# A change to a kernel

A Trainium2 kernel in raw Bass. Each change is traced through the code before it is run; then its result is given, and at the end why.

## The inputs

The reference program's inputs, by name, type and shape:

~~~text
L0_attn_x: float32 [4, 512, 128]
L0_attn_g1: float32 [128]
L0_attn_b1: float32 [128]
L0_attn_Wqkv_a: float32 [128, 384]
L0_attn_bqkv_a: float32 [384]
L0_attn_Wp_a: float32 [128, 128]
L0_attn_bp_a: float32 [128]
L0_attn_Wqkv_s: float32 [128, 384]
L0_attn_bqkv_s: float32 [384]
L0_attn_Wo_s: float32 [128, 128]
L0_attn_bo_s: float32 [128]
L0_attn_Wo: float32 [128, 128]
L0_attn_bo: float32 [128]
L0_attn_gm: float32 [128]
L0_attn_bm: float32 [128]
L0_attn_W1: float32 [128, 512]
L0_attn_b1m: float32 [512]
L0_attn_W2: float32 [512, 128]
L0_attn_b2m: float32 [128]
L0_ffn_attn_norm_w: float32 [128]
L0_ffn_ffn_norm_w: float32 [128]
L0_ffn_qkv_w: float32 [128, 1536]
L0_ffn_qkv_b: float32 [1536]
L0_ffn_proj_w: float32 [1024, 128]
L0_ffn_proj_b: float32 [128]
L0_ffn_attn_sink: float32 [16]
L0_ffn_gate_w: float32 [128, 32]
L0_ffn_gate_b: float32 [32]
L0_ffn_W_up: float32 [32, 128, 256]
L0_ffn_W_down: float32 [32, 128, 128]
~~~

## The kernel

This version passes the check below. Parts that the changes do not touch are left out, as marked.

~~~python
from contextlib import ExitStack
import concourse.bass as bass
from concourse import mybir
F32 = mybir.dt.float32
BF16 = mybir.dt.bfloat16
F16 = mybir.dt.float16
I32 = mybir.dt.int32
U32 = mybir.dt.uint32
ALU = mybir.AluOpType
ACT = mybir.ActivationFunctionType
AX = mybir.AxisListType
P = 128
D = 128
NB, SEQ = 4, 512
BPS = SEQ // P
NBLK = NB * BPS
EPS = 1e-5
HEADS, KVH, DH = 16, 4, 64
QCH = HEADS // 2
NCH = QCH + KVH // 2
VW = DH + 1
PAIRS = HEADS // 2
NE, TOPK, DFF = 32, 4, 128
# ... lines 24 to 48 left out
CONST_BF = {"ident": (0, P), "before": (P, 2 * P), "ones": (2 * P, 3 * P),
# ... lines 50 to 55 left out
    def link(ins):
        count[0] += 1
        ins.then_inc(sem, 1)
        eng.wait_ge(sem, count[0])
    link.count = count
    return link
def setup(nc, g, w, S):
    with ExitStack() as ctx:
        row = ctx.enter_context(nc.sbuf_tensor("rows_1", [1, NROW], F32))
        qkb = ctx.enter_context(nc.sbuf_tensor("qk_bias_row", [1, 2, NCH, P], F32))
# ... lines 66 to 70 left out
        turned = S("setup_turned")
# ... lines 72 to 74 left out
        def halves(t):
            half = KVH * DH
            return [(t[:, 0:4, 0:DH], 0), (t[:, 0:4, DH:P], half), (t[:, 4:8, 0:DH], 2 * half),
                    (t[:, 4:8, DH:P], 3 * half)]
        loads = [(g.const[:, :], w["const"]), (masks[:, :], w["const_bf"]),
                 (g.x[:, :, :], w["L0_attn_x"].rearrange("b (n p) d -> p (b n) d", p=P)),
                 (g.w_qk[:, QCH:NCH, :], w["L0_ffn_qkv_w"][:, HEADS * DH:(HEADS + KVH) * DH].rearrange("d (c e) -> d c e", e=P)),
                 (g.w_v[:, :], w["L0_ffn_qkv_w"][:, (HEADS + KVH) * DH:]),
                 (g.gate[:, :], w["L0_ffn_gate_w"])]
        for dst, at in halves(g.w_qk):
            loads.append((dst, w["L0_ffn_qkv_w"][:, at:at + 4 * DH].rearrange("d (c e) -> d c e", e=DH)))
        qb = w["L0_ffn_qkv_b"].rearrange("(o n) -> o n", o=1)
        for dst, at in halves(qkb[:, 0]):
            loads.append((dst, qb[:, at:at + 4 * DH].rearrange("d (c e) -> d c e", e=DH)))
        loads.append((qkb[:, 0, QCH:NCH, :], qb[:, HEADS * DH:(HEADS + KVH) * DH].rearrange("d (c e) -> d c e", e=P)))
        pw = w["L0_ffn_proj_w"]
        for dst, at in ((g.w_proj[0:DH, 0:4, :], 0), (g.w_proj[DH:P, 0:4, :], 256),
                        (g.w_proj[0:DH, 4:8, :], 512), (g.w_proj[DH:P, 4:8, :], 768)):
            loads.append((dst, pw[at:at + 256, :].rearrange("(c e) d -> e c d", e=DH)))
# ... lines 94 to 96 left out
        rowload("bv", w["L0_ffn_qkv_b"][(HEADS + KVH) * DH:])
# ... lines 98 to 112 left out
        for half in range(2):
            e0, e1 = half * NE // 2, (half + 1) * NE // 2
# ... lines 115 to 118 left out
        with nc.Block() as block:
# ... lines 120 to 131 left out
            def _(dve):
                dve.wait_ge(loaded, total)
                link = chained(dve, turned)
                link(dve.tensor_copy(g.const_bf[:, :], masks[:, :]))
                link(dve.tensor_scalar(g.w_qk[:, 0:QCH, :], g.w_qk[:, 0:QCH, :], DH ** -0.5, None, ALU.mult))
                link(dve.tensor_scalar(qkb[:, 0, 0:QCH, :], qkb[:, 0, 0:QCH, :], DH ** -0.5, None, ALU.mult))
                for dst, src in ((g.w_rot, g.w_qk[:, :, :]), (qkb[:, 1], qkb[:, 0])):
                    d = (dst[:, :, :] if dst is g.w_rot else dst).rearrange("p c (e t) -> p c e t", t=2)
# ... lines 140 to 145 left out
                for half in range(2):
                    for up in range(2):
                        link(dve.tensor_copy(row[:, a + 8 * up + half:a + 8 * up + 8:2],
                                             sink[:, 8 * up + 4 * half:8 * up + 4 * half + 4]))
                dve.wait_ge(spread, 1)
                dve.tensor_copy(g.qk_bias[:, :], banks[0][:, 0:2 * NCH]).then_inc(kept, 1)
# ... lines 152 to 158 left out
            def _(pe):
                pe.wait_ge(loaded, total)
                pe.wait_ge(made, 1)
                pe.wait_ge(turned, 13)
                for v in range(2):
                    for c in range(NCH):
                        pe.matmul(banks[0][:, v * NCH + c:v * NCH + c + 1], qkb[:, v, c, :], one[:, 0:1], start=True, stop=True)
# ... lines 166 to 169 left out
def normalise(nc, g, S, tag, src, out, plus=None):
    st = g.stat
    with ExitStack():
        roots, v_ready, rooted = S(f"{tag}_norm_chain"), S(f"{tag}_norm_var"), S(f"{tag}_norm_sqrt")
        with nc.Block() as block:
            @block.vector
            def _(dve):
# ... lines 177 to 183 left out
                link(dve.tensor_copy(st.mean[:, :], st.mv[:, :, 0]))
# ... lines 185 to 196 left out
                rsqrt(st.rr[:, :], st.v2[:, :], 2)
                link(dve.tensor_tensor(st.rr[:, :], st.rr[:, :], st.r[:, :], ALU.mult))
                for i in range(NBLK if out is not None else 0):
                    last = dve.tensor_scalar(out[:, i, :], src[:, i, :], st.mean[:, i:i + 1], st.r[:, i:i + 1],
                                             ALU.subtract, ALU.mult)
                if out is not None:
                    link(last)
                if plus is not None:
                    link(dve.tensor_tensor(out[:, :, :], out[:, :, :],
                                           plus.unsqueeze(1).broadcast_to([P, NBLK, D]), ALU.add))
# ... lines 207 to 212 left out
def sink_attention(nc, g, S, tag):
    with ExitStack() as ctx:
        def sb(name, shape, dt=F32):
            return ctx.enter_context(nc.sbuf_tensor(f"{tag}_{name}", shape, dt))
        hn = sb("hn", [P, BPS, D])
        hT = sb("hT", [P, SEQ])
        qT = sb("qT", [P, QCH, SEQ])
        kz = sb("kz", [P, KVH, SEQ])
        rope_a = sb("rope_a", [P, 2, SEQ])
        rope_b = sb("rope_b", [P, 2, SEQ])
        v = sb("v", [P, BPS, KVH, VW])
        probs = sb("probs", [P, 2, 2, 2 * P])
        v_high = sb("v_high", [P, BPS, KVH, VW], F16)
        v_low = sb("v_low", [P, BPS, KVH, VW], F16)
# ... lines 227 to 230 left out
        den = sb("den", [P, 2, 4])
        y = sb("y", [P, 2, HEADS, DH])
        yT = sb("yT", [P, QCH, P])
        scores = g.bank[0:3]
        turned = g.bank[3:5]
        av = g.bank[5:7]
        misc = g.bank[7]
        c = g.c
        ident, ident_bf = c.ident, c.ident_bf
        NP = BPS * PAIRS
        KCH = NCH - QCH
        ORDER = list(range(QCH, NCH)) + list(range(QCH))
        NR = NCH + KCH
        def adds_through(k):
            return k + 1 + min(k + 1, KCH)
        normed, hT_turned, hT_ready = S(tag + "_normed"), S(tag + "_hT_turned"), S(tag + "_hT")
        qk_made, roped_parts, roped = S(tag + "_qk"), S(tag + "_rope_parts"), S(tag + "_roped")
        v_made, v_ready = S(tag + "_v_made"), S(tag + "_v")
        scored, maxed, probed = S(tag + "_scored"), S(tag + "_maxed"), S(tag + "_probs")
        v_rounded, v_parted = S(tag + "_v_rounded"), S(tag + "_v_parted")
        p_turned, p_rounded, p_parted = S(tag + "_p_turned"), S(tag + "_p_rounded"), S(tag + "_p_parted")
# ... lines 252 to 295 stand in the diff
                        dve.wait_ge(scored, b * NP + n + 1)
                        w = keys(blk)
                        at = neg[:, blk, 4 * k + half:4 * k + 4:2]
                        link(dve.tensor_reduce(at, scores[n % 3][:, 0:2 * w].rearrange("p (h k) -> p h k", h=2),
                                               AX.X, ALU.max, negate=True))
                        dve.tensor_tensor(at, at, g.neg_sink[:, 4 * k + half:4 * k + 4:2], ALU.min).then_inc(maxed, 1)
                        if half:
                            dve.wait_ge(maxed, b * NP + n + 1)
                            dve.tensor_tensor(sinks[:, blk, 4 * k:4 * k + 4], neg[:, blk, 4 * k:4 * k + 4],
                                              g.neg_sink[:, 4 * k:4 * k + 4], ALU.subtract).then_inc(sink_sum, 1)
                    def part_probs(n):
                        m = 2 * keys(n // PAIRS)
                        dve.wait_ge(p_rounded, b * NP + n + 1)
                        dve.tensor_tensor(p_low[:, n % 2, 0:m // P, :], turned[n % 2][:, 0:m].rearrange("p (j q) -> p j q", q=P),
                                          p_high[:, n % 2, 0:m // P, :], ALU.subtract).then_inc(p_parted, 1)
                    def heads_out(m):
                        blk, k = divmod(m, PAIRS // 2)
                        dve.wait_ge(mixed, b * NP + 2 * m + 2)
                        dve.wait_ge(sinks_exp, b * NP // 2 + m + 1)
                        if k == 0 and blk >= 2:
                            dve.wait_ge(y_turned, b * 2 * BPS + 2 * (blk - 2) + 2)
                        a4 = av[m % 2][:, 0:4 * VW].rearrange("p (h e) -> p h e", e=VW)
                        d = den[:, m % 2, :]
                        link(dve.tensor_tensor(d, a4[:, :, DH], sinks[:, blk, 4 * k:4 * k + 4], ALU.add))
# ... lines 320 to 345 stand in the diff
                            pool.tensor_tensor(qT[:, k - KCH, :], rope_a[:, k % 2, :], rope_b[:, k % 2, :], ALU.add).then_inc(roped, 1)
                            if k == KCH:
                                pool.wait_ge(roped, b * NR + 2 * KCH + 1)
                            continue
                        for half in range(2):
                            lo = half * DH
# ... lines 352 to 364 stand in the diff
                        act.wait_ge(maxed, b * NP + n + 1)
                        if n >= 2:
                            act.wait_ge(p_turned, b * NP + n - 1)
                        w = keys(blk)
                        for h in range(2):
                            col = 4 * k + half + 2 * h
                            last = act.activation(probs[:, n % 2, h, 0:w], scores[n % 3][:, h * w:(h + 1) * w], ACT.Exp,
                                                  bias=neg[:, blk, col:col + 1])
                        last.then_inc(probed, 1)
                        if half:
                            act.wait_ge(sink_sum, b * NP // 2 + n // 2 + 1)
                            at = sinks[:, blk, 4 * k:4 * k + 4]
                            act.activation(at, at, ACT.Exp).then_inc(sinks_exp, 1)
                    def round_probs(n):
                        blk = n // PAIRS
                        act.wait_ge(p_turned, b * NP + n + 1)
                        if n >= 2:
                            act.wait_ge(mixed, b * NP + n - 1)
# ... lines 383 to 431 stand in the diff
                        pe.matmul(bank[:, 0:2 * w], ident_bf, mask, start=True, stop=False)
                        kv = 2 * (k >= 2) + half
                        for h in range(2):
                            last = pe.matmul(bank[:, h * w:(h + 1) * w], qT[:, 2 * k + h, blk * P:(blk + 1) * P],
                                             kz[:, kv, (blk + 1) * P - w:(blk + 1) * P], start=False, stop=h == 1)
                        last.then_inc(scored, 1)
                    def turn(n):
                        blk = n // PAIRS
                        pe.wait_ge(probed, b * NP + n + 1)
                        if n >= 2:
                            pe.wait_ge(p_parted, b * NP + n - 1)
                        nk = keys(blk) // P
                        for h in range(2):
                            for j in range(nk):
                                at = (h * nk + j) * P
                                last = pe.transpose(turned[n % 2][:, at:at + P], probs[:, n % 2, h, j * P:(j + 1) * P], ident)
                        last.then_inc(p_turned, 1)
                    def mix(n):
                        blk, pr = divmod(n, PAIRS)
# ... lines 451 to 456 stand in the diff
                        kv = 2 * (k >= 2) + half
                        for h in range(2):
                            q = 2 * h + half
                            for j in range(nk):
                                at = (slice(None), blk - nk + 1 + j, kv, slice(None))
                                for i, (p, vv) in enumerate(((p_high, v_low), (p_low, v_high), (p_high, v_high))):
# ... lines 463 to 501 stand in the diff
        def sb(name, shape, dt=F32):
            return ctx.enter_context(nc.sbuf_tensor(f"{tag}_{name}", shape, dt))
        hn = sb("rms_rows", [P, NBLK, D])
        hT = sb("rms_T", [P, NBLK * P])
        logit = sb("logits", [P, NBLK, NE])
        top = sb("top", [P, NBLK, 8])
        at8 = sb("top_at", [P, NBLK, 8], U32)
        at = sb("top_at_f", [P, NBLK, 8])
        picked = sb("picked", [P, TOPK, NBLK, NE])
        any16 = sb("picked_any", [P, NBLK, NE], BF16)
        any_a = sb("picked_a", [P, NBLK, NE])
        any_b = sb("picked_b", [P, NBLK, NE])
        e4 = sb("top_exp", [P, NBLK, TOPK])
        esum = sb("top_sum", [P, NBLK])
        count = sb("count", [P, NE, NBLK])
        upto = sb("count_upto", [P, NE, NBLK])
        slot_of = sb("slot_of", [P, NBLK, NE])
        work = sb("work", [P, NBLK, NE])
        ntile_i = sb("ntile_i", [P, NE], I32)
        ntile = sb("ntile", [P, NE])
        tile_end = sb("tile_end", [P, NE])
# ... lines 523 to 533 left out
        rows_ready, rows_out, turned, hT_ready = (S(tag + "_r_" + n) for n in ("rows", "rows_out", "turned", "hT"))
# ... lines 535 to 537 left out
        with nc.Block() as block:
            @block.scalar
            def _(act):
                for i in range(NBLK):
                    if i:
                        act.wait_ge(squared, i)
                    act.activation(square[:, :], g.u[:, i, :], ACT.Square, accum_out=g.stat.v2[:, i:i + 1]).then_inc(squared, 1)
                act.wait_ge(chain, 1)
                act.activation(g.stat.s[:, :], g.stat.v[:, :], ACT.Sqrt).then_inc(rooted, 1)
                for q in range(4):
                    act.wait_ge(turned, q + 1)
                    act.activation(hT[:, q * 512:(q + 1) * 512], g.bank[q][:, :], ACT.Copy, scale=c.col("ffn_w")).then_inc(hT_ready, 1)
# ... lines 550 to 552 left out
            def _(sp):
                for q in range(4):
                    sp.wait_ge(rows_ready, q + 1)
                    sp.dma_start(g.rows_dram.rearrange("(i p) d -> p i d", p=P)[:, 4 * q:4 * q + 4, :],
                                 hn[:, 4 * q:4 * q + 4, :]).then_inc(rows_out, 16)
                sp.wait_ge(rows_out, 64)
            @block.tensor
            def _(pe):
                for q in range(4):
                    pe.wait_ge(rows_ready, q + 1)
                    for j in range(4):
                        last = pe.transpose(g.bank[q][:, j * P:(j + 1) * P], hn[:, 4 * q + j, :], c.ident)
                    last.then_inc(turned, 1)
                for i in range(NBLK):
                    if i % 4 == 0:
                        pe.wait_ge(hT_ready, i // 4 + 1)
                    last = pe.matmul(g.bank[4][:, i * NE:(i + 1) * NE], hT[:, i * P:(i + 1) * P], g.gate[:, :], start=True, stop=True)
# ... lines 570 to 579 left out
                pe.matmul(g.bank[0][0:1, 0:P], owner[:, :], c.ident, start=True, stop=True).then_inc(owner_row, 1)
            @block.vector
            def _(dve):
                link = chained(dve, chain)
                st = g.stat
# ... lines 585 to 593 left out
                for i in range(NBLK):
                    last = dve.tensor_scalar(hn[:, i, :], g.u[:, i, :], st.r[:, i:i + 1], None, ALU.mult)
# ... lines 596 to 598 left out
                link(dve.tensor_tensor(logit[:, :, :], g.bank[4][:, :].rearrange("p (i e) -> p i e", e=NE),
                                       c.row("gate_b").unsqueeze(1).broadcast_to([P, NBLK, NE]), ALU.add))
# ... lines 601 to 606 left out
                dve.tensor_tensor(e4[:, :, :], top[:, :, 0:TOPK], top[:, :, 0:1].broadcast_to([P, NBLK, TOPK]), ALU.subtract).then_inc(exped, 1)
                link(dve.tensor_copy(at[:, :, :], at8[:, :, :]))
                iota = c.f("iota_e").unsqueeze(1).broadcast_to([P, NBLK, NE])
                for k in range(TOPK):
                    last = dve.tensor_tensor(picked[:, k], iota, at[:, :, k:k + 1].broadcast_to([P, NBLK, NE]), ALU.is_equal)
# ... lines 612 to 619 left out
                link(dve.tensor_tensor(r.weight[:, :].rearrange("p (i k) -> p i k", k=TOPK), e4[:, :, :],
                                       esum[:, :].unsqueeze(2).broadcast_to([P, NBLK, TOPK]), ALU.mult))
# ... lines 622 to 628 left out
                link(dve.tensor_tensor_scan(tile_end[:, :], c.f("iota_t")[:, 1:2].broadcast_to([P, NE]), ntile[:, :], 0.0, ALU.mult, ALU.add))
                link(dve.tensor_tensor(base[:, :], tile_end[:, :], ntile[:, :], ALU.subtract))
                link(dve.tensor_scalar(base[:, :], base[:, :], float(P), None, ALU.mult))
                link(dve.tensor_tensor(flat(upto), flat(upto), flat(count), ALU.subtract))
# ... lines 633 to 635 left out
                link(dve.tensor_tensor(slot_of[:, :, :], slot_of[:, :, :], base[:, :].unsqueeze(1).broadcast_to([P, NBLK, NE]), ALU.add))
# ... lines 637 to 658 left out
def experts(nc, g, S, tag, before):
# ... lines 660 to 664 left out
    with ExitStack() as ctx:
# ... lines 666 to 680 left out
        acted, a_turned, a_ready, downed, y_ready = (S(tag + "_e_" + n) for n in ("acted", "a_turned", "a", "downed", "y"))
        def over_steps(eng, step):
            for s in range(DEPTH + U):
                step(s, s % U, s // U, lambda k, s=s: s - k >= 0)
            with eng.Fori(1, TURNS) as t:
# ... lines 686 to 689 left out
        with nc.Block() as block:
            @block.gpsimd
            def _(pool):
                def gathers(t, first):
                    for q in range(2):
# ... lines 695 to 697 left out
                        pool.tensor_copy(idx[:, 4 * q:4 * q + 4], r.token[:, bass.DynSlice(t * U + 4 * q, 4)]).then_inc(idx_ready, 1)
# ... lines 699 to 702 left out
                        for j in range(4 * q, 4 * q + 4):
                            pool.indirect_dma_start(out=rows[:, j, :], out_offset=None, in_=g.rows_dram,
                                                    in_offset=bass.IndirectOffsetOnAxis(ap=idx[:, j:j + 1], axis=0)).then_inc(gathered[j], 16)
# ... lines 706 to 710 left out
            def _(pe):
                def step(s, r8, q, on):
# ... lines 713 to 716 left out
                    if on(0):
# ... lines 718 to 720 left out
                        pe.transpose(b_rows[r8 % 2][:, 0:P], rows[:, r8, :], c.ident).then_inc(x_turned, 1)
# ... lines 722 to 727 left out
                    if on(2):
# ... lines 729 to 731 left out
                        pe.transpose(b_act[r8 % 2][:, 0:P], act_rows[:, r8 % 2, :], c.ident).then_inc(a_turned, 1)
                    if on(3):
                        pe.wait_ge(a_ready, s - 2)
                        if not (isinstance(s, int) and s < 5):
                            pe.wait_ge(y_ready, s - 4)
# ... lines 737 to 740 left out
            def _(act):
                def step(s, r8, q, on):
                    if on(0):
# ... lines 744 to 746 left out
                        act.activation(rowsT[:, r8 % 2, :], b_rows[r8 % 2][:, 0:P], ACT.Copy, scale=c.col("ffn_w")).then_inc(x_ready, 1)
# ... lines 748 to 754 left out
            def _(dve):
                def step(s, r8, q, on):
# ... lines 757 to 767 left out
                    if on(3):
# ... lines 769 to 771 left out
                        dve.tensor_copy(y[:, (r8 - 3) % U, :], b_y[(r8 - 3) % 2][:, 0:D]).then_inc(y_ready, 1)
                over_steps(dve, step)
            @block.sync
            def _(sp):
                with sp.Fori(0, TILES // U) as t:
                    for j in range(U):
                        sp.wait_ge(y_ready, t * U + j + 1)
                        sp.dma_start(g.y_dram[bass.DynSlice((t * U + j) * P, P), :], y[:, j, :]).then_inc(stored[j], 16)
                for j in range(U):
                    sp.wait_ge(stored[j], TILES // U * 16)
def combine(nc, g, S, tag, before):
    r = g.routing
    with ExitStack() as ctx:
        def sb(name, shape, dt=F32):
            return ctx.enter_context(nc.sbuf_tensor(f"{tag}_{name}", shape, dt))
        BLKS = 2
# ... lines 788 to 793 left out
        idx_ready, added, started = (S(tag + "_c_" + n) for n in ("idx", "added", "started"))
        fetched = [S(f"{tag}_c_fetched{j}") for j in range(N)]
        with nc.Block() as block:
            @block.gpsimd
            def _(pool):
                def turn(t, first):
                    for q in range(BLKS):
                        if not first:
                            pool.wait_ge(added, t * N - N + TOPK * (q + 1))
                        pool.tensor_copy(idx[:, TOPK * q:TOPK * (q + 1)], r.slot[:, bass.DynSlice(t * N + TOPK * q, TOPK)]).then_inc(idx_ready, 1)
                        pool.wait_ge(idx_ready, t * 2 * BLKS + 2 * q + 2)
                        pool.tensor_tensor(fence[:, :], fence[:, :], fence[:, :], ALU.add).then_inc(idx_ready, 1)
                        for j in range(TOPK * q, TOPK * (q + 1)):
                            pool.indirect_dma_start(out=rows[:, j, :], out_offset=None, in_=g.y_dram,
                                                    in_offset=bass.IndirectOffsetOnAxis(ap=idx[:, j:j + 1], axis=0)).then_inc(fetched[j], 16)
# ... lines 809 to 813 left out
            def _(dve):
# ... lines 815 to 817 left out
                with dve.Fori(0, NBLK // BLKS) as t:
                    for j in range(N):
                        dve.wait_ge(fetched[j], t * 16 + 16 + fetched_before)
                        at = g.x[:, bass.DynSlice(t * BLKS + j // TOPK, 1), :].rearrange("p o d -> p (o d)")
                        dve.scalar_tensor_tensor(at, rows[:, j, :], r.weight[:, bass.DynSlice(t * N + j, 1)], at, ALU.mult, ALU.add).then_inc(added, 1)
                        dve.wait_ge(added, t * N + j + 1)
def setup_attention(nc, g, w, S):
    with ExitStack() as ctx:
        wa = ctx.enter_context(nc.sbuf_tensor("l_wqkv_a", [P, 3 * D], F32))
        ws = ctx.enter_context(nc.sbuf_tensor("l_wqkv_s", [P, 3 * D], F32))
        rows = ctx.enter_context(nc.sbuf_tensor("l_bias_rows", [1, 4, D], F32))
# ... lines 829 to 834 left out
        for k, (name, at) in enumerate((("L0_attn_bqkv_a", 0), ("L0_attn_bqkv_a", D), ("L0_attn_bqkv_s", 0), ("L0_attn_bqkv_s", D))):
# ... lines 836 to 871 left out
def window_and_linear(nc, g, S):
    with ExitStack() as ctx:
# ... lines 874 to 877 left out
        hn = sb("hn", [P, BPS, D])
# ... lines 879 to 898 left out
        yT = sb("yT", [P, 2, P])
        mT = sb("mT", [P, P])
        scores, turned = g.bank[0:2], g.bank[2:4]
        lin_bank, win_out, lin_out, misc = g.bank[4:8]
# ... lines 903 to 905 left out
        NP, NQ, NZ, NS = BPS * PAIRS, BPS * 4, 17, 16
        ones, normed, x_turned, x_ready = (S("l_" + n) for n in ("ones", "normed", "x_turned", "x"))
# ... lines 908 to 914 left out
        y_turned, yT_ready, m_made, m_ready, projected, added = (
            S("l_" + n) for n in ("y_turned", "yT", "m_made", "m", "projected", "added"))
        chain = S("l_chain")
        CHAIN = 17
# ... lines 919 to 923 left out
        with nc.Block() as block:
            @block.vector
            def _(dve):
                dve.memset(va[:, :, :, AE:AW], 1.0).then_inc(ones, 1)
                dve.memset(vs[:, :, :, AE:AW], 1.0).then_inc(ones, 1)
                with dve.Fori(0, NB) as b:
                    n_link = [0]
                    def link(ins):
                        n_link[0] += 1
                        ins.then_inc(chain, 1)
                        dve.wait_ge(chain, b * CHAIN + n_link[0])
                    blks = bass.DynSlice(b * BPS, BPS)
                    link(dve.tensor_tensor(hn[:, :, :], g.x[:, blks, :],
                                           g.stat.mean[:, blks].unsqueeze(2).broadcast_to([P, BPS, D]), ALU.subtract))
                    dve.tensor_tensor(hn[:, :, :], hn[:, :, :],
                                      g.stat.rr[:, blks].unsqueeze(2).broadcast_to([P, BPS, D]), ALU.mult).then_inc(normed, 1)
# ... lines 940 to 976 left out
                    dve.tensor_tensor(state[:, :, :], misc[:, 0:(BPS - 1) * AH * AW].rearrange("p (m n) -> p m n", n=AH * AW),
                                      c.f("blockdiag").unsqueeze(1).broadcast_to([P, BPS - 1, AH * AW]), ALU.mult).then_inc(st_ready, 1)
# ... lines 979 to 984 left out
                    def copy_probs(n):
# ... lines 986 to 990 left out
                        dve.tensor_copy(probsT[:, n % 2, 0:m // P, :], turned[n % 2][:, 0:m].rearrange("p (j q) -> p j q", q=P)).then_inc(p_copied_v, 1)
                    def causal(m):
# ... lines 993 to 995 left out
                        dve.tensor_tensor(linT[:, m % 2], lin_bank[:, :].rearrange("p (h q) -> p h q", q=P),
                                          c.f("causal_t").unsqueeze(1).broadcast_to([P, 4, P]), ALU.mult).then_inc(l_masked, 1)
                    def outs(blk):
                        i = blk % 2
                        dve.wait_ge(mixed, b * NP + (blk + 1) * PAIRS)
                        if blk >= 2:
                            dve.wait_ge(y_turned, b * BPS + blk - 1)
                        a = win_out[:, 0:AH * AW].rearrange("p (h e) -> p h e", e=AW)
                        link(dve.reciprocal(den[:, 0, :], a[:, :, AE]))
                        dve.tensor_tensor(yy[:, i, 0, :].rearrange("p (h e) -> p h e", e=AE), a[:, :, 0:AE],
                                          den[:, 0, :].unsqueeze(2).broadcast_to([P, AH, AE]), ALU.mult).then_inc(w_out, 1)
# ... lines 1007 to 1010 left out
                        dve.tensor_tensor(yy[:, i, 1, :].rearrange("p (h e) -> p h e", e=AE), a[:, :, 0:AE],
                                          den[:, 1, :].unsqueeze(2).broadcast_to([P, AH, AE]), ALU.mult).then_inc(l_out, 1)
                    def add_proj(blk):
                        dve.wait_ge(projected, b * BPS + blk + 1)
                        at = g.u[:, bass.DynSlice(b * BPS + blk, 1), :].rearrange("p o d -> p (o d)")
                        ins = dve.tensor_tensor(at, misc[:, 0:D], at, ALU.add)
                        ins.then_inc(added, 1)
# ... lines 1018 to 1031 left out
            def _(act):
                with act.Fori(0, NB) as b:
                    act.wait_ge(x_turned, b + 1)
                    act.activation(xT[:, :], misc[:, :], ACT.Identity, scale=c.col("g1"), bias=c.col("b1")).then_inc(x_ready, 1)
                    for k in range(NZ):
# ... lines 1037 to 1047 left out
                        if k > 2 * NCK:
                            act.wait_ge(q_made, b * 9 + k - 8)
                            act.wait_ge(dup_made, b * NS + k - 2)
                            act.activation(high[:, (k - 1) % 2, :], whole[:, (k - 1) % 2, :], ACT.Copy).then_inc(high_made, 1)
# ... lines 1052 to 1067 left out
                    def copy_probs(n):
# ... lines 1069 to 1073 left out
                        act.activation(probsT[:, n % 2, 0:m // P, :], turned[n % 2][:, 0:m].rearrange("p (j q) -> p j q", q=P),
                                       ACT.Copy).then_inc(p_copied_a, 1)
                    for n in range(NP + 6):
# ... lines 1077 to 1081 left out
                        if m >= 0 and m % PAIRS == 0:
                            blk = m // PAIRS
                            act.wait_ge(y_turned, b * BPS + blk + 1)
                            act.activation(yT[:, :, :], misc[:, 0:2 * P].rearrange("p (j q) -> p j q", q=P), ACT.Copy).then_inc(yT_ready, 1)
                        if m >= 0 and m % PAIRS == 1:
                            blk = m // PAIRS
                            act.wait_ge(m_made, b * BPS + blk + 1)
                            act.activation(mT[:, :], misc[:, 0:P], ACT.Identity, bias=c.col("bp_a")).then_inc(m_ready, 1)
            @block.tensor
            def _(pe):
                pe.wait_ge(ones, 2)
                with pe.Fori(0, NB) as b:
                    pe.wait_ge(normed, b + 1)
# ... lines 1095 to 1128 left out
                    def turn(n):
# ... lines 1130 to 1135 left out
                        for h in range(2):
                            for j in range(nk):
                                at = (h * nk + j) * P
# ... lines 1139 to 1177 left out
                    for n in range(NP + 6):
# ... lines 1179 to 1189 left out
                        if m >= 0 and m // PAIRS < BPS:
                            blk = m // PAIRS
                            if m % PAIRS == 0:
                                pe.wait_ge(l_out, b * BPS + blk + 1)
                                if blk:
                                    pe.wait_ge(added, b * BPS + blk)
                                for q in range(2):
                                    last = pe.transpose(misc[:, q * P:(q + 1) * P], yy[:, blk % 2, q, :], c.ident)
                                last.then_inc(y_turned, 1)
                            if m % PAIRS == 1:
                                pe.wait_ge(yT_ready, b * BPS + blk + 1)
                                pe.matmul(misc[:, 0:P], g.w_p[:, :], yT[:, 0, :], start=True, stop=False)
                                pe.matmul(misc[:, 0:P], g.w_os[:, :], yT[:, 1, :], start=False, stop=True).then_inc(m_made, 1)
                            if m % PAIRS == 2:
                                pe.wait_ge(m_ready, b * BPS + blk + 1)
                                pe.matmul(misc[:, 0:D], mT[:, :], g.w_o[:, :], start=True, stop=True).then_inc(projected, 1)
                    pe.wait_ge(added, b * BPS + BPS)
def mlp(nc, g, S):
    with ExitStack() as ctx:
# ... lines 1209 to 1211 left out
        hn = sb("hn", [P, BPS, D])
        hT = sb("hT", [P, SEQ])
        mid = sb("mid", [P, NCK, SEQ])
        c = g.c
        start, normed, turned, hT_ready, upped, gelued, downed, added, chain = (
            S("m_" + n) for n in ("start", "normed", "turned", "hT", "upped", "gelu", "downed", "added", "chain"))
        rows, ups, downs = g.bank[0], g.bank[1:5], g.bank[5:7]
        with nc.Block() as block:
            @block.vector
            def _(dve):
                dve.tensor_tensor(g.x[:, :, :], g.x[:, :, :], g.u[:, :, :], ALU.add).then_inc(start, 1)
                dve.wait_ge(start, 1)
                dve.tensor_tensor(g.x[:, :, :], g.x[:, :, :], c.row("b2m").unsqueeze(1).broadcast_to([P, NBLK, D]), ALU.add).then_inc(start, 1)
                dve.wait_ge(start, 2)
                with dve.Fori(0, NB) as b:
                    blks = bass.DynSlice(b * BPS, BPS)
                    dve.tensor_tensor(hn[:, :, :], g.u[:, blks, :],
                                      g.stat.mean[:, blks].unsqueeze(2).broadcast_to([P, BPS, D]), ALU.subtract).then_inc(chain, 1)
                    dve.wait_ge(chain, b + 1)
                    dve.tensor_tensor(hn[:, :, :], hn[:, :, :],
                                      g.stat.r[:, blks].unsqueeze(2).broadcast_to([P, BPS, D]), ALU.mult).then_inc(normed, 1)
                    dve.wait_ge(turned, b + 1)
                    dve.tensor_scalar(hT[:, :], rows[:, :], c.col("gm"), c.col("bm"), ALU.mult, ALU.add).then_inc(hT_ready, 1)
                    for blk in range(BPS):
                        dve.wait_ge(downed, b * BPS + blk + 1)
                        at = g.x[:, bass.DynSlice(b * BPS + blk, 1), :].rearrange("p o d -> p (o d)")
                        dve.tensor_tensor(at, downs[blk % 2][:, 0:D], at, ALU.add).then_inc(added, 1)
# ... lines 1239 to 1245 left out
            def _(pe):
                with pe.Fori(0, NB) as b:
                    pe.wait_ge(normed, b + 1)
                    for j in range(BPS):
                        last = pe.transpose(rows[:, j * P:(j + 1) * P], hn[:, j, :], c.ident)
                    last.then_inc(turned, 1)
                    pe.wait_ge(hT_ready, b + 1)
                    for k in range(NCK):
                        pe.matmul(ups[k][:, :], g.w1[:, k * P:(k + 1) * P], hT[:, :], start=True, stop=True).then_inc(upped, 1)
                    pe.wait_ge(gelued, b * NCK + NCK)
                    for blk in range(BPS):
                        if blk >= 2:
                            pe.wait_ge(added, b * BPS + blk - 1)
# ... lines 1259 to 1262 left out
                    pe.wait_ge(added, b * BPS + BPS)
def build(nc, w, out):
    with ExitStack() as ctx:
# ... lines 1266 to 1269 left out
        def S(name):
            if name[:3] not in ("f1_", "f2_"):
                return ctx.enter_context(nc.semaphore(name))
            if name[3:] not in half_sems:
                half_sems[name[3:]] = ctx.enter_context(nc.semaphore("ffn_" + name[3:]))
            return half_sems[name[3:]]
# ... lines 1276 to 1280 left out
        g.w_proj = sb("w_proj", [P, QCH, D])
# ... lines 1282 to 1298 left out
        g.qk_bias = sb("qk_bias", [P, 2 * NCH])
        g.bank = [ctx.enter_context(nc.psum_tensor(f"bank{i}", [P, 512], F32)) for i in range(8)]
# ... lines 1301 to 1303 left out
        st.mean, st.v, st.v2, st.s, st.t, st.r, st.rr = (
            sb("st_" + n, [P, NBLK]) for n in ("mean", "var", "var2", "root", "work", "r", "rr"))
# ... lines 1306 to 1322 left out
        c.ident, c.cos, c.sin = f("ident"), f("cos"), f("sin")
# ... lines 1324 to 1326 left out
        c.row_bv = c.row("bv")
# ... lines 1328 to 1330 left out
        for half, tag in enumerate(("f1", "f2")):
# ... lines 1332 to 1416 left out
~~~

## The check

Each version is built for the chip and then run in the instruction-level simulator with its race detector on. The run must end, and the outputs must be finite and agree with the reference within bounds. A version can fail by a data race, a semaphore race, a deadlock, NaN or inf, wrong values, a read of memory that it has not written, or a refusal by the build. The simulator fills memory that was never written with NaN and refuses most reads of bytes that still belong to an earlier tile. The race detector takes semaphore waits and drains, with what follows from them, as order. Queue order serves between TensorE's matmuls and transposes, except in the row-tile case below; on another engine it does not order a compute instruction's write after an earlier compute instruction's read, whatever the distance. It also counts as data races, when nothing orders them, two engines on one PSUM bank and 32-partition quadrant, reads included; two matmuls from different row tiles of one tiling mode into one bank and quadrant; and two Pool instructions in which different Q7 cores both read or both write the same 16 partitions, the cores being counted from each operand's start partition. A wait on an engine's compute instruction covers its earlier compute instructions. Most reads of SBUF or PSUM bytes last written under another tensor's name are refused, padding included.

## Change 1, to the kernel above

~~~diff
--- before.py
+++ after.py
@@ -252,44 +252,57 @@
         mixed, sink_sum, sinks_exp, y_ready = S(tag + "_mixed"), S(tag + "_sink_sum"), S(tag + "_sinks"), S(tag + "_y")
         y_turned, yT_ready, projected, added = S(tag + "_y_turned"), S(tag + "_yT"), S(tag + "_proj"), S(tag + "_added")
         chain, ones, zeroed = S(tag + "_chain"), S(tag + "_ones"), S(tag + "_zeroed")
-        CHAIN = 65
+        centred = S(tag + "_centred")
+        qk_banks = (scores[0:2], turned)
+        v_banks = (scores[2], av[0])
+        NEXT_NORM, NEXT_TURN, TAIL_TURN, TAIL_PROJECT = 1, 4, 2, 4
+        CHAIN = 64
         def keys(blk):
             return P if blk == 0 else 2 * P
         with nc.Block() as block:
             @block.vector
             def _(dve):
                 dve.memset(v[:, :, :, DH:VW], 1.0).then_inc(ones, 1)
-                with dve.Fori(0, NB) as b:
+                def rows_norm(b):
+                    blks = bass.DynSlice(b * BPS, BPS)
+                    dve.tensor_tensor(hn[:, :, :], g.x[:, blks, :],
+                                      g.stat.mean[:, blks].unsqueeze(2).broadcast_to([P, BPS, D]), ALU.subtract).then_inc(centred, 1)
+                    dve.wait_ge(centred, b + 1)
+                    dve.tensor_tensor(hn[:, :, :], hn[:, :, :],
+                                      g.stat.rr[:, blks].unsqueeze(2).broadcast_to([P, BPS, D]), ALU.mult).then_inc(normed, 1)
+                def add_proj(b, blk):
+                    dve.wait_ge(projected, b * BPS + blk + 1)
+                    at = g.u[:, bass.DynSlice(b * BPS + blk, 1), :].rearrange("p o d -> p (o d)")
+                    dve.tensor_tensor(at, misc[:, 0:D], at, ALU.add).then_inc(added, 1)
+                def rope(b, tail):
+                    for k, ch in enumerate(ORDER):
+                        dve.wait_ge(qk_made, b * NCH + k + 1)
+                        if k >= 2:
+                            dve.wait_ge(roped, b * NR + adds_through(k - 2))
+                        ba, bb = qk_banks[k % 2]
+                        dve.scalar_tensor_tensor(rope_a[:, k % 2, :], ba[:, :], g.qk_bias[:, ch:ch + 1], c.cos,
+                                                 ALU.add, ALU.mult)
+                        dve.scalar_tensor_tensor(rope_b[:, k % 2, :], bb[:, :], g.qk_bias[:, NCH + ch:NCH + ch + 1], c.sin,
+                                                 ALU.add, ALU.mult).then_inc(roped_parts, 1)
+                        if k in (4, 6):
+                            h = (k - 4) // 2
+                            dve.wait_ge(v_made, b * 2 + h + 1)
+                            for j in range(2):
+                                last = dve.tensor_tensor(
+                                    v[:, 2 * h + j, :, 0:DH],
+                                    v_banks[h][:, j * KVH * DH:(j + 1) * KVH * DH].rearrange("p (h e) -> p h e", e=DH),
+                                    c.row_bv.rearrange("p (h e) -> p h e", e=DH), ALU.add)
+                            last.then_inc(v_ready, 1)
+                        if k == TAIL_PROJECT + 1 and tail is not None:
+                            add_proj(tail, BPS - 1)
+                    dve.wait_ge(v_rounded, b + 1)
+                    dve.tensor_tensor(v_low[:, :, :, :], v[:, :, :, :], v_high[:, :, :, :], ALU.subtract).then_inc(v_parted, 1)
+                def pairs(b, last):
                     n_link = [0]
                     def link(ins):
                         n_link[0] += 1
                         ins.then_inc(chain, 1)
                         dve.wait_ge(chain, b * CHAIN + n_link[0])
-                    blks = bass.DynSlice(b * BPS, BPS)
-                    link(dve.tensor_tensor(hn[:, :, :], g.x[:, blks, :],
-                                           g.stat.mean[:, blks].unsqueeze(2).broadcast_to([P, BPS, D]), ALU.subtract))
-                    dve.tensor_tensor(hn[:, :, :], hn[:, :, :],
-                                      g.stat.rr[:, blks].unsqueeze(2).broadcast_to([P, BPS, D]), ALU.mult).then_inc(normed, 1)
-                    for k, ch in enumerate(ORDER):
-                        dve.wait_ge(qk_made, b * NCH + k + 1)
-                        if k >= 2:
-                            dve.wait_ge(roped, b * NR + adds_through(k - 2))
-                        ba, bb = (av, turned)[k % 2]
-                        dve.scalar_tensor_tensor(rope_a[:, k % 2, :], ba[:, :], g.qk_bias[:, ch:ch + 1], c.cos,
-                                                 ALU.add, ALU.mult)
-                        dve.scalar_tensor_tensor(rope_b[:, k % 2, :], bb[:, :], g.qk_bias[:, NCH + ch:NCH + ch + 1], c.sin,
-                                                 ALU.add, ALU.mult).then_inc(roped_parts, 1)
-                        if k in (3, 5):
-                            h = (k - 3) // 2
-                            dve.wait_ge(v_made, b * 2 + h + 1)
-                            vb = (misc, scores[2])[h]
-                            for j in range(2):
-                                last = dve.tensor_tensor(
-                                    v[:, 2 * h + j, :, 0:DH], vb[:, j * KVH * DH:(j + 1) * KVH * DH].rearrange("p (h e) -> p h e", e=DH),
-                                    c.row_bv.rearrange("p (h e) -> p h e", e=DH), ALU.add)
-                            last.then_inc(v_ready, 1)
-                    dve.wait_ge(v_rounded, b + 1)
-                    dve.tensor_tensor(v_low[:, :, :, :], v[:, :, :, :], v_high[:, :, :, :], ALU.subtract).then_inc(v_parted, 1)
                     def row_max(n):
                         blk, pr = divmod(n, PAIRS)
                         k, half = divmod(pr, 2)
@@ -320,26 +333,31 @@
                         link(dve.reciprocal(d, d))
                         dve.tensor_tensor(y[:, blk % 2, 4 * k:4 * k + 4, :], a4[:, :, 0:DH],
                                           d.unsqueeze(2).broadcast_to([P, 4, DH]), ALU.mult).then_inc(y_ready, 1)
-                    def add_proj(blk):
-                        dve.wait_ge(projected, b * BPS + blk + 1)
-                        at = g.u[:, bass.DynSlice(b * BPS + blk, 1), :].rearrange("p o d -> p (o d)")
-                        dve.tensor_tensor(at, misc[:, 0:D], at, ALU.add).then_inc(added, 1)
                     row_max(0)
-                    for n in range(NP + 8):
+                    for n in range(NP + 2):
                         if n + 1 < NP:
                             row_max(n + 1)
                         if 0 <= n - 1 < NP:
                             part_probs(n - 1)
                         if n >= 3 and (n - 3) % 2 == 0 and (n - 3) // 2 < NP // 2:
                             heads_out((n - 3) // 2)
-                        if n >= PAIRS + 6 and (n - PAIRS - 6) % PAIRS == 0 and (n - PAIRS - 6) // PAIRS < BPS:
-                            add_proj((n - PAIRS - 6) // PAIRS)
+                        if n >= PAIRS + 6 and (n - PAIRS - 6) % PAIRS == 0:
+                            add_proj(b, (n - PAIRS - 6) // PAIRS)
+                        if n == NEXT_NORM and not last:
+                            rows_norm(b + 1)
                     assert n_link[0] == CHAIN, n_link[0]
+                rows_norm(0)
+                rope(0, None)
+                with dve.Fori(0, NB - 1) as b:
+                    pairs(b, False)
+                    rope(b + 1, b)
+                pairs(NB - 1, True)
+                add_proj(NB - 1, BPS - 1)
             @block.gpsimd
             def _(pool):
                 pool.memset(kz[:, :, :], 0.0).then_inc(zeroed, 1)
                 pool.wait_ge(zeroed, 1)
-                with pool.Fori(0, NB) as b:
+                def add_rotary(b):
                     for k in range(NCH):
                         pool.wait_ge(roped_parts, b * NCH + k + 1)
                         if k >= KCH:
@@ -352,13 +370,24 @@
                             pool.tensor_tensor(kz[lo:lo + DH, 2 * k + half, :], rope_a[lo:lo + DH, k % 2, :],
                                                rope_b[lo:lo + DH, k % 2, :], ALU.add).then_inc(roped, 1)
                             pool.wait_ge(roped, b * NR + 2 * k + half + 1)
+                add_rotary(0)
+                with pool.Fori(0, NB - 1) as b:
+                    add_rotary(b + 1)
             @block.scalar
             def _(act):
-                with act.Fori(0, NB) as b:
+                def scale_rows(b):
                     act.wait_ge(hT_turned, b + 1)
                     act.activation(hT[:, :], misc[:, :], ACT.Copy, scale=c.col("attn_w")).then_inc(hT_ready, 1)
+                def copy_y(b, j):
+                    act.wait_ge(y_turned, b * 2 * BPS + j + 1)
+                    if j % 2 == 0 and j >= 2:
+                        act.wait_ge(projected, b * BPS + j // 2)
+                    act.activation(yT[:, 4 * (j % 2):4 * (j % 2) + 4, :], misc[:, :].rearrange("p (j q) -> p j q", q=P),
+                                   ACT.Copy).then_inc(yT_ready, 1)
+                def round_values(b):
                     act.wait_ge(v_ready, b * 2 + 2)
                     act.activation(v_high[:, :, :, :], v[:, :, :, :], ACT.Copy).then_inc(v_rounded, 1)
+                def pairs(b, last):
                     def exps(n):
                         blk, pr = divmod(n, PAIRS)
                         k, half = divmod(pr, 2)
@@ -383,49 +412,82 @@
                         m = 2 * keys(blk)
                         act.activation(p_high[:, n % 2, 0:m // P, :], turned[n % 2][:, 0:m].rearrange("p (j q) -> p j q", q=P),
                                        ACT.Copy).then_inc(p_rounded, 1)
-                    def copy_y(j):
-                        act.wait_ge(y_turned, b * 2 * BPS + j + 1)
-                        if j % 2 == 0 and j >= 2:
-                            act.wait_ge(projected, b * BPS + j // 2)
-                        act.activation(yT[:, 4 * (j % 2):4 * (j % 2) + 4, :], misc[:, :].rearrange("p (j q) -> p j q", q=P),
-                                       ACT.Copy).then_inc(yT_ready, 1)
-                    for n in range(NP + 8):
+                    for n in range(NP + 1):
                         if n < NP:
                             exps(n)
                         if 0 <= n - 1 < NP:
                             round_probs(n - 1)
                         m = n - PAIRS - 4
-                        if m >= 0 and m % PAIRS < 2 and m // PAIRS < BPS:
-                            copy_y(2 * (m // PAIRS) + m % PAIRS)
+                        if n < NP and m >= 0 and m % PAIRS < 2:
+                            copy_y(b, 2 * (m // PAIRS) + m % PAIRS)
+                        if n == NEXT_TURN + 1 and not last:
+                            scale_rows(b + 1)
+                def tail(b):
+                    for j in (2 * BPS - 2, 2 * BPS - 1):
+                        copy_y(b, j)
+                scale_rows(0)
+                round_values(0)
+                with act.Fori(0, NB - 1) as b:
+                    pairs(b, False)
+                    tail(b)
+                    round_values(b + 1)
+                pairs(NB - 1, True)
+                tail(NB - 1)
             @block.tensor
             def _(pe):
                 pe.wait_ge(ones, 1)
-                with pe.Fori(0, NB) as b:
+                def turn_rows(b):
                     pe.wait_ge(normed, b + 1)
                     for j in range(BPS):
                         last = pe.transpose(misc[:, j * P:(j + 1) * P], hn[:, j, :], ident)
                     last.then_inc(hT_turned, 1)
+                def turn_y(b, j):
+                    blk = j // 2
+                    if j % 2 == 0:
+                        pe.wait_ge(y_ready, b * NP // 2 + (blk + 1) * PAIRS // 2)
+                        if blk:
+                            pe.wait_ge(added, b * BPS + blk)
+                    else:
+                        pe.wait_ge(yT_ready, b * 2 * BPS + j)
+                    for q in range(4):
+                        ch = 4 * (j % 2) + q
+                        last = pe.transpose(misc[:, q * P:(q + 1) * P], y[:, blk % 2, 2 * ch:2 * ch + 2, :].rearrange("p h e -> p (h e)"), ident)
+                    last.then_inc(y_turned, 1)
+                def project(b, blk):
+                    pe.wait_ge(yT_ready, b * 2 * BPS + 2 * blk + 2)
+                    for ch in range(QCH):
+                        last = pe.matmul(misc[:, 0:D], yT[:, ch, :], g.w_proj[:, ch, :], start=ch == 0, stop=ch == QCH - 1)
+                    last.then_inc(projected, 1)
+                def products(b, tail):
                     pe.wait_ge(hT_ready, b + 1)
                     for k in range(NCH):
                         if k >= 2:
                             pe.wait_ge(roped_parts, b * NCH + k - 1)
-                        ba, bb = (av, turned)[k % 2]
+                        elif k == 1 and tail is not None:
+                            pe.wait_ge(p_parted, tail * NP + NP)
+                        ba, bb = qk_banks[k % 2]
                         ch = ORDER[k]
                         pe.matmul(ba[:, :], g.w_qk[:, ch, :], hT[:, :], start=True, stop=True)
                         pe.matmul(bb[:, :], g.w_rot[:, ch, :], hT[:, :], start=True, stop=True).then_inc(qk_made, 1)
+                        if k == 1 and tail is not None:
+                            pe.wait_ge(y_ready, tail * NP // 2 + NP // 2)
                         if k in (1, 2):
-                            vb = (misc, scores[2])[k - 1]
                             for j in range(2):
                                 blk = 2 * (k - 1) + j
-                                last = pe.matmul(vb[:, j * KVH * DH:(j + 1) * KVH * DH], hT[:, blk * P:(blk + 1) * P],
+                                last = pe.matmul(v_banks[k - 1][:, j * KVH * DH:(j + 1) * KVH * DH], hT[:, blk * P:(blk + 1) * P],
                                                  g.w_v[:, :], start=True, stop=True)
                             last.then_inc(v_made, 1)
+                        if tail is not None:
+                            if k in (TAIL_TURN, TAIL_TURN + 1):
+                                turn_y(tail, 2 * BPS - 2 + k - TAIL_TURN)
+                            if k == TAIL_PROJECT:
+                                project(tail, BPS - 1)
+                def pairs(b, is_last):
                     def score(n):
                         blk, pr = divmod(n, PAIRS)
                         k, half = divmod(pr, 2)
-                        if n == 0:
-                            pe.wait_ge(roped, b * NR + NR)
-                            pe.wait_ge(v_parted, b + 1)
+                        if blk == 0 and half == 0:
+                            pe.wait_ge(roped, b * NR + adds_through(KCH + 2 * k + 1))
                         w = keys(blk)
                         bank = scores[n % 3]
                         mask = c.first if blk == 0 else c.band
@@ -451,6 +513,8 @@
                         k, half = divmod(pr, 2)
                         m = n // 2
                         pe.wait_ge(p_parted, b * NP + n + 1)
+                        if n == 0:
+                            pe.wait_ge(v_parted, b + 1)
                         if half == 0 and m >= 2:
                             pe.wait_ge(y_ready, b * NP // 2 + m - 1)
                         nk = keys(blk) // P
@@ -463,39 +527,34 @@
                                     last = pe.matmul(av[m % 2][:, q * VW:(q + 1) * VW], p[:, n % 2, h * nk + j, :], vv[at],
                                                      start=j == 0 and i == 0, stop=j == nk - 1 and i == 2)
                         last.then_inc(mixed, 1)
-                    def turn_y(j):
-                        blk = j // 2
-                        if j % 2 == 0:
-                            pe.wait_ge(y_ready, b * NP // 2 + (blk + 1) * PAIRS // 2)
-                            if blk:
-                                pe.wait_ge(added, b * BPS + blk)
-                        else:
-                            pe.wait_ge(yT_ready, b * 2 * BPS + j)
-                        for q in range(4):
-                            ch = 4 * (j % 2) + q
-                            last = pe.transpose(misc[:, q * P:(q + 1) * P], y[:, blk % 2, 2 * ch:2 * ch + 2, :].rearrange("p h e -> p (h e)"), ident)
-                        last.then_inc(y_turned, 1)
-                    def project(blk):
-                        pe.wait_ge(yT_ready, b * 2 * BPS + 2 * blk + 2)
-                        for ch in range(QCH):
-                            last = pe.matmul(misc[:, 0:D], yT[:, ch, :], g.w_proj[:, ch, :], start=ch == 0, stop=ch == QCH - 1)
-                        last.then_inc(projected, 1)
                     for n in range(3):
                         score(n)
-                    for n in range(NP + 8):
+                    for n in range(NP + 1):
                         if n < NP:
                             turn(n)
                         if n + 3 < NP:
                             score(n + 3)
-                        if 1 <= n <= NP:
+                        if n >= 1:
                             mix(n - 1)
+                        if n == NEXT_TURN and not is_last:
+                            turn_rows(b + 1)
                         m = n - PAIRS - 3
-                        if m >= 0 and m // PAIRS < BPS:
+                        if m >= 0 and n < NP:
                             if m % PAIRS < 2:
-                                turn_y(2 * (m // PAIRS) + m % PAIRS)
+                                if m == 0 and not is_last:
+                                    pe.wait_ge(hT_ready, b + 2)
+                                turn_y(b, 2 * (m // PAIRS) + m % PAIRS)
                             if m % PAIRS == 2:
-                                project(m // PAIRS)
-                    pe.wait_ge(added, b * BPS + BPS)
+                                project(b, m // PAIRS)
+                turn_rows(0)
+                products(0, None)
+                with pe.Fori(0, NB - 1) as b:
+                    pairs(b, False)
+                    products(b + 1, b)
+                pairs(NB - 1, True)
+                for j in (2 * BPS - 2, 2 * BPS - 1):
+                    turn_y(NB - 1, j)
+                project(NB - 1, BPS - 1)
 def route(nc, g, S, tag):
     c, r = g.c, g.routing
     with ExitStack() as ctx:
~~~

### Trace

**Step 1. The diff in order.**
- Hunk 1, setup: adds semaphore `centred`. `qk_banks = (scores[0:2], turned)` is banks 0,1 and banks 3,4. `v_banks = (scores[2], av[0])` is banks 2 and 5. `CHAIN` goes from 65 to 64.
- Hunk 1, vector: `rows_norm` (hn, `centred`, `normed`), `add_proj` (misc = bank 7, g.u), `rope` (rope_a, rope_b, v, v_low) and `pairs`.
- Hunk 2, vector: `pairs` runs `range(NP + 2)` and calls `rows_norm(b + 1)` at n = 1. The loop is peeled: rope(0), then three turns of pairs(b) and rope(b + 1), then pairs(3) and add_proj.
- Hunk 3, Pool: the additions become `add_rotary`. Scalar: `scale_rows`, `copy_y` and `round_values` move out, and a `tail` is added.
- Hunk 4, scalar loop and tensor engine: `products(b, tail)` carries the last block's turn and projection. The wait of `score` changes from `roped` at NR plus `v_parted` to a partial `roped` count.
- Hunk 5, `mix`: receives the `v_parted` wait.
- Hunk 6, tensor loop: `turn_rows(b + 1)` at n = 4, and the final `added` wait is removed.

**Step 2. Constants.** NP = 4·8 = 32, QCH = 8, NCH = 10, KCH = 2, NR = 12. `adds_through(k)` is k + 1 + min(k + 1, 2). The removed chained instruction is the hn subtraction, now on `centred`, so 65 − 1 = 64 agrees with `CHAIN`. `heads_out` runs at n = 3, 5, ..., 33, which is 16 calls inside `range(34)`. In-loop `add_proj` fires at n = 14, 22, 30 for blocks 0, 1, 2; block 3 comes from rope at k = 5 or from the end. The counts close.

**Step 3. Can hn be overwritten while it is still being turned?** `rows_norm(b + 1)` at n = 1 writes hn, whose last readers are the transposes of `turn_rows(b)`. Those precede `hT_turned`, `hT_ready` and the products, and the vector engine has already waited on `qk_made` in rope(b). The two vector writes are joined by `dve.wait_ge(centred, b + 1)`. This is ordered.

**Step 4. Is bank 7 free at `turn_rows(b + 1)`?** At n = 4 the tensor engine has passed `turn(4)`, which waits `probed` ≥ 32b + 5. That needs `maxed` from row_max(4), a vector instruction after the tail `add_proj` in rope(b), so the last read of misc is covered. Then `turn_y(b, 0)` at n = 11 overwrites misc after `pe.wait_ge(hT_ready, b + 2)`, which covers scale_rows(b + 1). For the last batch no rows are turned there, and the guard is skipped consistently. hT is rewritten by the scalar engine only after `hT_turned`, hence after the products of batch b. No fault.

**Step 5. Are the old users of banks 0 to 5 finished when products(b + 1) starts?** Scores 29, 30, 31 lie in banks 2, 0, 1, and `turn(31)` waited for their exponentials. Turned banks 3,4 wait on `p_parted` at NP. av[0] waits on `y_ready` at 16 before the k = 2 value product. Within the products, step k waits `roped_parts` ≥ 10b + k − 1, so vector step k − 2, on the same bank pair, has been read. Entry into the products is safe.

**Step 6. Is the exit from the products safe?** The last steps use `ba, bb = qk_banks[k % 2]`:
- k = 8 writes banks 0,1 after `roped_parts` ≥ 10b + 7, so vector steps 0 to 6 are done.
- k = 9 writes banks 3,4 after `roped_parts` ≥ 10b + 8, so vector steps 0 to 7 are done.

The vector read of step 8 signals 10b + 9, and no line in the products waits for it. The turn and projection pieces sit at k = 2, 3, 4 and cannot cover it.

**Step 7. What does `score(0)` wait for?** The new lines are `if blk == 0 and half == 0:` and `pe.wait_ge(roped, b * NR + adds_through(KCH + 2 * k + 1))`. For n = 0, k = 0 this is adds_through(3) = 4 + 2 = 6. The sixth Pool addition belongs to rope step 3, so it says nothing of step 8.

Next, `bank = scores[n % 3]` is bank 0, and `pe.matmul(bank[:, 0:2 * w], ident_bf, mask, start=True, stop=False)` writes columns 0 to 255 on all partitions. Meanwhile vector step 8 executes `dve.scalar_tensor_tensor(rope_a[:, k % 2, :], ba[:, :], ...)` with ba = bank 0 and columns 0 to 511.

Is there another path? Tensor queue order serves only against its own k = 8 product. The strongest vector signal it holds is 10b + 8, from step 7. Step 8's read must also wait on the vector side for `roped` ≥ adds_through(6) = 9 and follows step 7 in the queue, so it can easily still be pending. Nothing orders the read and the write.

`score(1)` has half = 1, so it makes no wait and writes bank 1, where the `bb` read of step 8 is equally exposed. `score(2)` writes bank 2 after adds_through(5) = 8; its value read was at vector step 4, so that one is covered by `roped_parts` 8.

The old code had qk on av and turned, and waited all 12 additions before n = 0. Here both protections went away together. The Trainium skill's page "PSUM — Partial Sum Buffer" says two engines on one bank and quadrant at once are a collision that the hardware does not arbitrate, so mere overlap is a fault, besides the lost q values of that chunk.

**Step 8. Turned banks after step 9.** `turn(0)` writes bank 3 after `probed`, hence after `maxed` from row_max(0), which follows all of rope on the vector queue. That access is ordered, unlike `score(0)`.

**Step 9. Remaining places.**
- The partial `roped` count itself covers the operands: pair group k needs qT chunks 2k and 2k + 1, which are order positions KCH + 2k and KCH + 2k + 1. All kz additions come earlier.
- v_low is first used in `mix(0)`, after `v_parted`.
- rope(b + 1) rewrites v after `v_made`, after the last mix.
- y's second half is rewritten in the next batch after the vector engine's `projected` wait in rope.
- Deadlock: tail `turn_y(6)` needs `added` for block 2, given at vector n = 30. The projection at k = 4 needs `yT_ready` from the scalar `tail`, which runs before `round_values`. Vector step 5 needs `projected`, already queued on the tensor engine. No cycle appears.

**Step 10. Weighing.** One fault stands: the first `score(0)` and `score(1)` after the products overwrite banks 0 and 1 with no wait on vector rope step 8. It already occurs in the first batch. The missing order holds on every schedule, so the race detector should report it before any value is compared. Wrong values would be a later consequence. The forecast is a data race on PSUM.

Verdict before the run: it fails with a data race (chance of passing: 4 in 100).

### Result

The version failed with a data race.

~~~text
PsumBankConflict: PSUM bank conflict (core 0): DVE READ(bank0) and the earlier PE WRITE(bank0) both use PSUM bank 0, partitions 0-31, and nothing orders them: the earlier instruction is PE instruction #71 and engine DVE is only synchronized with PE instructions through #66.
Prior Instruction I-2380 :  PE Matmult out=[dt.float32@bank0_set+128:[[512, 128], [1, 128]]] in=[dt.float32@f1_kz_set:[[2048, 128], [1, 128]], dt.float32@f1_qT_set+512:[[4096, 128], [1, 128]]] start_tensor_calc=False stop_tensor_calc=True tile_size=(128, 128) tile_position=(0, 0)  update:S[ffn_scored]++1
Current Instruction I-439 : DVE TensorScalarPtr wait:S[ffn_roped]>=9 out=[dt.float32@f1_rope_a_set:[[1024, 128], [1, 512]]] in=[dt.float32@bank0_set:[[512, 128], [1, 512]], dt.float32@qk_bias_set+6:[[20, 128], [1, 1]], dt.float32@const_set+128:[[2211, 128], [1, 512]]] op0=AluOpType.add reverse0=False op1=AluOpType.mult reverse1=False apply_transpose=False is_tensor_scalar_addr=False is_scalar_tensor_tensor=True is_tensor_tensor_scan=False negate_second_output=False 
~~~

## Trying a fix

Step 7 found this fault. The write is PE #71, the second product of `score(0)` in bank 0; the read is DVE rope step 8, shown by `ffn_roped` >= 9 and `qk_bias` offset 6. Before `score(0)` the tensor engine needs `roped_parts` at NCH - 1, which also frees bank 1 for `score(1)`.

~~~diff
--- before.py
+++ after.py
@@ -487,4 +487,6 @@
                         blk, pr = divmod(n, PAIRS)
                         k, half = divmod(pr, 2)
+                        if n == 0:
+                            pe.wait_ge(roped_parts, b * NCH + NCH - 1)
                         if blk == 0 and half == 0:
                             pe.wait_ge(roped, b * NR + adds_through(KCH + 2 * k + 1))
~~~

Count 10b + 9 is raised by the `rope_b` instruction of step 8, so it covers both reads, of bank 0 and bank 1; bank 2 was already read before count 10b + 8. No deadlock is expected: step 8 needs only its product, already queued, and nine Pool additions, none of which waits for scores. Step 9 reads banks 3 and 4, which `turn(0)` and `turn(1)` reach only after `maxed`. The remaining risk is a second fault in the peeled loop that the first one hid. Chance of passing: 88 in 100.

The patched version passed the check.

The run confirms that one more wait before `score(0)` clears the reported conflict; the patched version was not run on a chip. The patch cures the fault and keeps the bank layout and the partial `roped` counts. It gives up any overlap of `score(0)` with the two reads of rope step 8. The end of `products`, after k = 9, would serve as well. No run tested bank 1 alone.

## Why change 1 failed

The deciding rule is the check's own: a tensor-engine write and a vector read of one PSUM bank and quadrant need an order. The Trainium skill's PSUM page states it for hardware: at once they raise an error, and the read mostly returns wrong data. A chip would be harmed when they overlap, and also when the write comes first, because the read of step 8 then takes score values in place of the q product (not run). Before the change, the rope products used `av` and `turned`, and `score(0)` waited for all 12 additions.

The trace in hindsight. The forecast was right, by the real cause. Step 7 decided it, with step 6's count that eight `roped_parts` signals reach only vector step 7; both hold.

Recounted: CHAIN is 32 row maxima plus 2 × 16 in `heads_out`, 64; adds_through(3) = 6; adds_through(5) = 8.

The pass of the patched version, which adds only one wait, settles for the checker the doubts closed in steps 3 to 5, 8 and 9: reuse of hn, bank 7, the entry into the products, `turn(0)` and the deadlock question. Bank 1, also named in step 7, is not in the message; the patch covers it. No deciding step rested on left-out lines.

To carry over. When a change moves one phase's PSUM banks onto those of the next and shortens the wait between them, count for each bank the last reader of the old phase and check that the new phase's first write is ordered after that reader, by a wait on its signal or on one that follows from it.
